# A change to a kernel

A Trainium2 kernel in raw Bass. Each change is traced through the code before it is run; then its result is given, and at the end why.

## The inputs

From the reference program:

~~~python
kernel_name = 'mk_xattn_ffn_d2_seqx_r8_b82d88'
~~~

The reference program's inputs, by name, type and shape:

~~~text
x: float32 [1, 1024, 128]
ctx_1024: float32 [1, 6404, 128]
L0_xattn_ln_m_g: float32 [128]
L0_xattn_ln_m_b: float32 [128]
L0_xattn_ln_l_g: float32 [128]
L0_xattn_ln_l_b: float32 [128]
L0_xattn_Wq: float32 [128, 1024]
L0_xattn_Wkv: float32 [128, 2048]
L0_xattn_Wout: float32 [1024, 128]
L0_ffn_controller: float32 [128, 32, 4]
L0_ffn_f1: float32 [128, 32, 4, 32]
L0_ffn_bias: float32 [32, 4, 32]
L0_ffn_f2: float32 [32, 4, 32, 128]
L1_xattn_w_cq: float32 [128]
L1_xattn_b_cq: float32 []
L1_xattn_w_c: float32 [128]
L1_xattn_b_c: float32 []
L1_xattn_w_q: float32 [128]
L1_xattn_b_q: float32 []
L1_xattn_W_l: float32 [128, 512]
L1_xattn_b_l: float32 [128]
L1_ffn_Wc: float32 [128, 32, 4]
L1_ffn_bc: float32 [32, 4]
L1_ffn_W1: float32 [32, 4, 128, 32]
L1_ffn_b1: float32 [32, 4, 32]
L1_ffn_W2: float32 [32, 4, 128, 32]
L1_ffn_b2: float32 [32, 4, 128]
~~~

## The kernel

This version passes the check below. Parts that the changes do not touch are left out, as marked.

~~~python
from contextlib import ExitStack
import concourse.bass as bass
from concourse import mybir
F32 = mybir.dt.float32
F16 = mybir.dt.float16
BF16 = mybir.dt.bfloat16
ALU = mybir.AluOpType
ACT = mybir.ActivationFunctionType
AX = mybir.AxisListType
P = 128
TOKENS, CONTEXT, D = 1024, 6404, 128
TOKEN_TILES = TOKENS // P
CTX_TILES = CONTEXT // P
CTX_ROWS = CTX_TILES * P
# ... lines 15 to 20 stand in the diff
KEY_COLS = KEY_TILES * P
LATENT_COL = CTX_TILES * P
BANK = 512
K_CHUNKS = -(-KEYS // BANK)
V_GROUPS = -(-KEY_TILES // 8)
VCOLS = 2 * DH + 1
BODY = 14
BODIES = FULL_TILES // BODY
LOOP_TILES = BODY * BODIES
# ... lines 30 to 33 left out
REST_STEPS = TOKEN_TILES // 2
# ... lines 35 to 50 left out
class Scope(ExitStack):
# ... lines 52 to 55 left out
    def sb(self, name, shape, dtype=F32):
        return self.enter_context(self.nc.sbuf_tensor(f"{self.name}_{name}", shape, dtype))
    def ps(self, name, shape, dtype=F32):
        return self.enter_context(self.nc.psum_tensor(f"{self.name}_{name}", shape, dtype))
    def sem(self, name):
        sem = self.nc.alloc_semaphore(name=f"{self.name}_{name}")
# ... lines 62 to 79 left out
def norm_moments(dve, steps, ns, lo, hi, n=P):
# ... lines 81 to 83 left out
    steps.done(dve.tensor_tensor(b, st[0:n, lo:hi, 1], st[0:n, lo:hi, 4], op=ALU.subtract))
# ... lines 85 to 87 left out
    steps.link(dve.tensor_tensor(b, b, b, op=ALU.mult))
    dve.scalar_tensor_tensor(var, b, 0.25, var, ALU.mult, ALU.add).then_inc(ns.var_ready, 1)
def norm_rstd(dve, steps, ns, lo, hi, turn, n=P):
# ... lines 91 to 93 left out
    steps.link(dve.tensor_tensor(a, r, r, op=ALU.mult))
    steps.link(dve.tensor_tensor(a, a, var, op=ALU.mult))
    steps.link(dve.tensor_scalar(a, a, -0.5, 1.5, ALU.mult, ALU.add))
    steps.link(dve.tensor_tensor(r, r, a, op=ALU.mult))
# ... lines 98 to 100 left out
def normalize(dve, out, in_, ns, t, n=P):
    return dve.tensor_scalar(out, in_, ns.mean[0:n, t:t + 1], ns.rstd[0:n, t:t + 1], ALU.subtract, ALU.mult)
# ... lines 103 to 108 left out
def stage_prepare(nc, pers, A):
    sc = Scope(nc, "prep", pers.whole)
    with sc:
        ctx = sc.sb("ctx", [P, CTX_TILES, D])
        tail = sc.sb("tail", [TAIL, D])
        lat = sc.sb("lat", [P, TOKEN_TILES, D])
        wq = sc.sb("wq", [P, HEADS * DH])
        wkv = sc.sb("wkv", [P, 2 * HEADS * DH])
# ... lines 117 to 130 left out
        w_high = sc.sem("w_high")
        w_done = sc.sem("w_done")
        X, kvh, kvl, ident = pers.X, pers.kvh, pers.kvl, pers.ident
        def tiles_of(c):
            return [t for t in range(4 * c, min(4 * c + 4, KEY_TILES))]
        def width(c):
            return min(BANK, KEYS - c * BANK)
        block = sc.enter_context(nc.Block())
        @block.sync
        def _(sp):
            sp.dma_start(X[:, :, :], A["x"][0].rearrange("(t p) d -> p t d", p=P)).then_inc(x_in, 16)
            body = A["ctx"][0, 0:CTX_ROWS, :].rearrange("(p t) d -> p t d", p=P)
            for n in range(CL):
                sp.dma_start(ctx[:, n * PER:(n + 1) * PER, :], body[:, n * PER:(n + 1) * PER, :])\
                  .then_inc(ctx_in[n], 16)
            sp.dma_start(tail[:, :], A["ctx"][0, CTX_ROWS:CONTEXT, :]).then_inc(tail_in, 16)
        @block.scalar
        def _(act):
            for n, v in enumerate((A["ln_m_g"], A["ln_m_b"], A["ln_l_g"], A["ln_l_b"])):
                act.dma_start(gains[:, n:n + 1], column(v)).then_inc(g_in, 16)
            act.dma_start(wkv[:, :], A["wkv"]).then_inc(w_in, 16)
            act.dma_start(wq[:, :], A["wq"]).then_inc(w_in, 16)
            norm_sqrt(act, nx, 0, TOKEN_TILES, 1)
            norm_sqrt(act, nl, 0, TOKEN_TILES, 1)
            for n in range(CL):
                norm_sqrt(act, nk, n * PER, (n + 1) * PER, n + 1)
# ... lines 157 to 167 stand in the diff
                if c >= NF:
                    act.wait_ge(low_ready, c - NF + 1)
                w = width(c)
                parts = []
                for t in tiles_of(c):
                    n = TAIL if t == FULL_TILES else P
                    kind = 2 if CTX_TILES <= t < FULL_TILES else 0
                    o = (t % 4) * P
                    if parts and parts[-1][2] == kind:
                        parts[-1][1] = o + n
                    else:
                        parts.append([o, o + n, kind])
                for o0, o1, kind in parts:
                    g, b = gains[:, kind:kind + 1], gains[:, kind + 1:kind + 2]
# ... lines 182 to 188 left out
        @block.gpsimd
        def _(pool):
            pool.memset(ident[:, :], 0.0).then_inc(zeroed, 1)
# ... lines 192 to 197 stand in the diff
            dve.wait_ge(x_in, 16)
            for t in range(TOKEN_TILES):
                last = dve.bn_stats(nx.stats[:, t, :], X[:, t, :])
# ... lines 201 to 218 left out
            steps.link(dve.bn_stats(nk.stats[0:TAIL, CTX_TILES, :], tail[:, :]))
            norm_moments(dve, steps, nk, CTX_TILES, CTX_TILES + 1, TAIL)
            norm_rstd(dve, steps, nk, 0, CTX_TILES, CL)
            norm_rstd(dve, steps, nk, CTX_TILES, CTX_TILES + 1, CL + 1, TAIL)
            def low_parts(c):
# ... lines 224 to 226 left out
                dve.tensor_tensor(kvl[:, k], full[:, c % NF, 0:width(c)], kvh[:, k], op=ALU.subtract)\
                   .then_inc(low_ready, 1)
            for c in range(K_CHUNKS):
                for t in tiles_of(c):
                    if t < CTX_TILES:
                        i = normalize(dve, ctx[:, t, :], ctx[:, t, :], nk, t)
                    elif t < FULL_TILES:
                        i = normalize(dve, lat[:, t - CTX_TILES, :], lat[:, t - CTX_TILES, :], nl, t - CTX_TILES)
                    else:
                        i = normalize(dve, tail[:, :], tail[:, :], nk, CTX_TILES, TAIL)
                    i.then_inc(tile_ready, 1)
                if c >= 2:
# ... lines 239 to 252 stand in the diff
            for c in range(K_CHUNKS):
                if c >= NF:
                    pe.wait_ge(high_ready, c - NF + 1)
                for t in tiles_of(c):
                    pe.wait_ge(tile_ready, t + 1)
                    n = TAIL if t == FULL_TILES else P
                    src = ctx[:, t, :] if t < CTX_TILES else lat[:, t - CTX_TILES, :] if t < FULL_TILES else tail[:, :]
                    last = pe.transpose(T[c % NF][:, (t % 4) * P:(t % 4) * P + n], src, ident[0:n, 0:n])
                last.then_inc(transposed, 1)
def stage_attention(nc, pers, A):
    sc = Scope(nc, "att", pers.whole)
    with sc:
        kc = sc.sb("kc", [P, 2, KEY_COLS], F16)
        kd = sc.sb("kd", [P, 2, KEY_COLS], F16)
        v = sc.sb("v", [P, 2, KEY_TILES, VCOLS], F16)
# ... lines 268 to 275 left out
        top = sc.sb("top", [P, TOKEN_TILES])
        rden = sc.sb("rden", [P, TOKEN_TILES])
        zeros = sc.sb("zeros", [P, BANK], F16)
        warm = sc.sb("warm", [1, 1])
# ... lines 280 to 291 stand in the diff
        EXP0, NORM0, TAKEN0, REDUCED0 = 1, 1, 2, 2
        def dyn(i, size=1):
            return bass.ds(i, size)
        def kwidth(c):
            return min(BANK, KEYS - c * BANK)
        def bank(c):
# ... lines 298 to 311 stand in the diff
                if c >= 4:
                    pe.wait_ge(k_split, a * K_CHUNKS + c - 3)
                elif not first:
                    pe.wait_ge(k_split, a * K_CHUNKS)
                    pe.wait_ge(exp_done, EXP0 + (a - 1) * KEY_TILES - (1 if c < 2 else 0))
                    pe.wait_ge(max_copied, a * MAX_SLOTS)
                r = kvh[:, c * BANK:c * BANK + kwidth(c)]
                rl = kvl[:, c * BANK:c * BANK + kwidth(c)]
                wh = pers.wk_h[:, dyn(a), :, :].rearrange("p a r d -> p (a r d)")
                wl = pers.wk_l[:, dyn(a), :, :].rearrange("p a r d -> p (a r d)")
                pe.matmul(bank(c), wh, r, start=True, stop=False)
                pe.matmul(bank(c), wh, rl, start=False, stop=False)
                pe.matmul(bank(c), wl, r, start=False, stop=True).then_inc(k_projected, 1)
            def project_v(a, g):
                if g >= 2:
                    pe.wait_ge(v_split, a * V_GROUPS + g - 1)
                else:
                    pe.wait_ge(q_split, a * 4 + 2 * g + 2)
                wh = pers.wv_h[:, dyn(a * DH, DH)]
                wl = pers.wv_l[:, dyn(a * DH, DH)]
                for t in group(g):
                    n = TAIL if t == FULL_TILES else P
                    o = X[0:n, g % 2, (t % 8) * DH:(t % 8 + 1) * DH]
                    th, tl = kvh[:, t * P:t * P + n], kvl[:, t * P:t * P + n]
                    pe.matmul(o, th, wh, start=True, stop=False)
                    pe.matmul(o, th, wl, start=False, stop=False)
                    last = pe.matmul(o, tl, wh, start=False, stop=True)
                last.then_inc(v_projected, 1)
            def project_q(a, i, first):
                if not first:
                    pe.wait_ge(top_placed, a)
                r = kvh[:, LATENT_COL + i * BANK:LATENT_COL + (i + 1) * BANK]
                rl = kvl[:, LATENT_COL + i * BANK:LATENT_COL + (i + 1) * BANK]
                wh = pers.wq_h[:, dyn(a), :, :].rearrange("p a r d -> p (a r d)")
                wl = pers.wq_l[:, dyn(a), :, :].rearrange("p a r d -> p (a r d)")
# ... lines 347 to 363 stand in the diff
                    pe.wait_ge(k_split, (m + 1) * K_CHUNKS)
                    pe.wait_ge(q_split, (m + 1) * 4)
                    pe.wait_ge(v_split, (m + 1) * V_GROUPS)
# ... lines 367 to 374 left out
            def rest_step(m, r):
                if r == 0:
                    pe.wait_ge(max_copied, (m + 1) * MAX_SLOTS)
                else:
                    pe.wait_ge(rest_reduced, m * REST_STEPS + r)
                par = m % 2
                for i in range(2):
                    j = 2 * r + i
                    lhs = qc[:, dyn(par), j * P:(j + 1) * P].rearrange("p a q -> p (a q)")
                    rhs = kc[:, dyn(par), REST_COL:KEYS].rearrange("p a q -> p (a q)")
                    last = pe.matmul(X[:, i, 0:REST], lhs, rhs, start=True, stop=True)
                last.then_inc(rest_scored, 1)
            def spread_top(m):
                pe.wait_ge(top_ready, m + 1)
                for j in range(TOKEN_TILES):
                    o = X[DH:P, j // 4, (j % 4) * P:(j % 4 + 1) * P]
                    last = pe.matmul(o, top[:, j:j + 1].to_broadcast([P, DH]), ident[:, :], start=True, stop=True)
                last.then_inc(top_spread, 1)
            def score(b, t, tile, after_projection):
                if after_projection is None:
                    pe.wait_ge(exp_done, EXP0 + b * KEY_TILES + tile - 1)
                elif after_projection:
                    pe.wait_ge(k_split, (b + 2) * K_CHUNKS)
                else:
                    pe.wait_ge(exp_done, EXP0 + b * KEY_TILES)
                par = b % 2
                st = S[t % 2]
                for lhs, rhs, start in ((kc, qc, True), (kd, qd, False)):
# ... lines 403 to 409 left out
            def apply_high(b, t, tile, n=P):
                par = b % 2
                high = v[0:n, dyn(par), dyn(tile), 0:DH + 1].rearrange("p a t c -> p (a t c)")
                low = v[0:n, dyn(par), dyn(tile), DH + 1:VCOLS].rearrange("p a t c -> p (a t c)")
                pe.wait_ge(exp_done, EXP0 + b * KEY_TILES + tile + 1)
                if n < P:
                    wait_on_zeros()
                for j in range(TOKEN_TILES):
                    w = prob[t % 2][0:n, :].bitcast(BF16)[:, 2 * j * P + 1:2 * (j + 1) * P:2]
                    o = (j % 4) * (DH + 1)
                    pe.matmul(O[:, j // 4, o:o + DH + 1], w, high, start=False, stop=False, skip_group_check=True)
                    pe.matmul(O[:, j // 4, o:o + DH], w, low, start=False, stop=False, skip_group_check=True)
            def apply_low(b, t, tile, n=P):
                high = v[0:n, dyn(b % 2), dyn(tile), 0:DH + 1].rearrange("p a t c -> p (a t c)")
                pe.wait_ge(prob_split, b * KEY_TILES + tile + 1)
                if n < P:
                    wait_on_zeros()
                for j in range(TOKEN_TILES):
                    w = prob_low[t % 2][0:n, j * P:(j + 1) * P]
                    o = (j % 4) * (DH + 1)
                    last = pe.matmul(O[:, j // 4, o:o + DH + 1], w, high, start=False, stop=True,
                                     skip_group_check=True)
                last.then_inc(applied, 1)
            def attend(b, with_max):
                m = b + 1
                pe.wait_ge(top_placed, b + 1)
                pe.wait_ge(normalized, NORM0 + b)
# ... lines 437 to 444 stand in the diff
                    apply_high(b, t, tile)
                    if with_max:
                        max_slot(m, slot[0], slot[1], slot[2], ready)
                    apply_low(b, t, tile)
                    score(b, t, tile + 2, None)
                for u in range(BODY):
                    tile_step(u, u, (u // MAX_CHUNKS, u % MAX_CHUNKS, u), u == 0)
# ... lines 452 to 458 stand in the diff
                        rest_step(m, t - LOOP_TILES)
# ... lines 460 to 485 stand in the diff
                        act.activation(o, bank(n), ACT.Copy).then_inc(k_high, 1)
                    elif what == "q":
                        act.wait_ge(q_projected, a * 2 + n + 1)
                        o = qc[:, dyn(par), n * BANK:(n + 1) * BANK].rearrange("p a q -> p (a q)")
                        act.activation(o, X[:, n, :], ACT.Copy).then_inc(q_high, 1)
                    elif what == "v":
                        copy_v(a, n)
                    elif what == "top":
                        place_top(a - 1)
            def copy_v(a, n):
                par = a % 2
                act.wait_ge(v_projected, a * V_GROUPS + n + 1)
                whole = [t for t in group(n) if t < FULL_TILES]
                w = len(whole)
                o = v[:, dyn(par), whole[0]:whole[0] + w, 0:DH].rearrange("p a t c -> p (a t) c")
                last = act.activation(o, X[:, n % 2, 0:w * DH].rearrange("p (t c) -> p t c", c=DH), ACT.Copy)
                if w < len(group(n)):
                    o = v[0:TAIL, dyn(par), FULL_TILES, 0:DH].rearrange("p a c -> p (a c)")
                    last = act.activation(o, X[0:TAIL, n % 2, w * DH:(w + 1) * DH], ACT.Copy)
                last.then_inc(v_high, 1)
            def place_top(m):
                act.wait_ge(top_spread, m + 1)
                o = qd[DH:P, dyn(m % 2), :].rearrange("p a q -> p (a q)")
                act.activation(o, X[DH:P, :, :].rearrange("p a q -> p (a q)"), ACT.Copy, scale=-1.0, bias=LIFT)\
                   .then_inc(top_placed, 1)
            def copy_slot(m, j, half, c, slot, banks=X):
# ... lines 512 to 518 left out
                act.activation(o[:, :], banks[:, :, :].rearrange("p a q -> p (a q)"), ACT.Copy).then_inc(max_copied, 1)
            def exp(b, t, tile, n=P):
                act.wait_ge(scored, b * KEY_TILES + tile + 1)
                if t >= 2:
                    act.wait_ge(applied, b * KEY_TILES + tile - 1)
# ... lines 524 to 531 stand in the diff
                    if with_max:
                        copy_slot(m, u // MAX_CHUNKS, u // MAX_CHUNKS, u % MAX_CHUNKS, u)
                with act.Fori(1, BODIES) as jj:
                    for u in range(BODY):
                        exp(b, BODY + u + 1, jj * BODY + u + 1)
                        if with_max:
                            copy_slot(m, jj * 2 + u // MAX_CHUNKS, u // MAX_CHUNKS, u % MAX_CHUNKS, jj * BODY + u)
                for t in range(LOOP_TILES + 1, KEY_TILES):
# ... lines 540 to 556 stand in the diff
            def split_k(a, c):
                par = a % 2
                dve.wait_ge(k_high, a * K_CHUNKS + c + 1)
                k = slice(c * BANK, c * BANK + kwidth(c))
                o = kd[0:DH, dyn(par), k].rearrange("p a q -> p (a q)")
                h = kc[0:DH, dyn(par), k].rearrange("p a q -> p (a q)")
                dve.tensor_tensor(o, bank(c)[0:DH, :], h, op=ALU.subtract).then_inc(k_split, 1)
            def split_v(a, g):
                par = a % 2
                dve.wait_ge(v_high, a * V_GROUPS + g + 1)
                whole = [t for t in group(g) if t < FULL_TILES]
# ... lines 568 to 572 left out
                last = dve.tensor_tensor(o, x, h, op=ALU.subtract)
                if n < len(group(g)):
                    o = v[0:TAIL, dyn(par), FULL_TILES, DH + 1:VCOLS].rearrange("p a c -> p (a c)")
                    h = v[0:TAIL, dyn(par), FULL_TILES, 0:DH].rearrange("p a c -> p (a c)")
                    last = dve.tensor_tensor(o, X[0:TAIL, g % 2, n * DH:(n + 1) * DH], h, op=ALU.subtract)
                last.then_inc(v_split, 1)
            def split_q(a, i):
                par = a % 2
                dve.wait_ge(q_high, a * 2 + i + 1)
                k = slice(i * BANK, (i + 1) * BANK)
                top_half = qc[0:DH, dyn(par), k].rearrange("p a q -> p (a q)")
# ... lines 584 to 596 stand in the diff
                        split_v(a, n)
            def take_slot(m, j, half, c, slot, fold=True):
                dve.wait_ge(max_copied, m * MAX_SLOTS + slot + 1)
# ... lines 600 to 605 left out
                if c == MAX_CHUNKS - 1 and fold:
                    fold_tile(m, j, half)
            def fold_tile(m, j, half):
                r = running[half]
                dve.wait_ge(max_taken, (m * TOKEN_TILES + j + 1) * (MAX_CHUNKS - 1) + TAKEN0)
                dve.tensor_tensor(r[:, 0:BANK], r[:, 0:BANK], r[:, BANK:2 * BANK], op=ALU.max).then_inc(folded, 1)
                dve.wait_ge(folded, m * TOKEN_TILES + j + 1)
                dve.tensor_reduce(loop_max[:, dyn(j)], r[:, 0:BANK], axis=AX.X, op=ALU.max).then_inc(max_reduced, 1)
            def rest_step(m, r):
                dve.wait_ge(rest_scored, m * REST_STEPS + r + 1)
                dve.tensor_reduce(rest_max[:, 2 * r:2 * r + 2], X[:, :, 0:REST], axis=AX.X, op=ALU.max)\
                   .then_inc(rest_reduced, 1)
            def finish_max(m):
                dve.wait_ge(rest_reduced, (m + 1) * REST_STEPS)
                dve.wait_ge(max_reduced, (m + 1) * TOKEN_TILES + REDUCED0)
                dve.tensor_tensor(top[:, :], loop_max[:, :], rest_max[:, :], op=ALU.max).then_inc(top_ready, 1)
            def split(b, t, tile, n=P):
                dve.wait_ge(exp_done, EXP0 + b * KEY_TILES + tile + 1)
                p = prob[t % 2][0:n, :]
                dve.tensor_tensor(prob_low[t % 2][0:n, :], p, p.bitcast(BF16)[:, 1:2 * TOKENS:2], op=ALU.subtract)\
                   .then_inc(prob_split, 1)
            def take_before(m, jj, u, fold=True):
                if u:
                    take_slot(m, jj * 2 + (u - 1) // MAX_CHUNKS, (u - 1) // MAX_CHUNKS, (u - 1) % MAX_CHUNKS,
                              jj * BODY + u - 1)
                else:
# ... lines 632 to 639 stand in the diff
                        take_before(m, 0, u)
                with dve.Fori(1, BODIES) as jj:
                    for u in range(BODY):
# ... lines 643 to 656 stand in the diff
                dve.reciprocal(r, sums[:, :, :, DH]).then_inc(inverted, 1)
                dve.wait_ge(inverted, b + 1)
                for i in range(2):
                    o = att[:, 4 * i:4 * i + 4, dyn(b * DH, DH)]
                    last = dve.tensor_tensor(o, sums[:, i, :, 0:DH], spread_columns(rden[:, 4 * i:4 * i + 4], DH),
# ... lines 662 to 691 stand in the diff
    with sc:
        wout = sc.sb("w", [P, KT, D])
        att_t = [sc.sb(f"att_t{n}", [P, KT, P]) for n in range(2)]
# ... lines 695 to 698 left out
        X, att, ident = pers.X, pers.att, pers.ident
        block = sc.enter_context(nc.Block())
        @block.sync
        def _(sp):
            sp.dma_start(wout[:, :, :], A["wout"].rearrange("(k p) d -> p k d", p=P)).then_inc(w_in, 16)
        @block.tensor
        def _(pe):
# ... lines 706 to 731 left out
        @block.scalar
        def _(act):
            for j in range(TOKEN_TILES):
                o, i = copy(act, j, 0)
                act.activation(o, i, ACT.Copy).then_inc(front_copied, 1)
        @block.vector
        def _(dve):
            for j in range(TOKEN_TILES + 1):
                if j < TOKEN_TILES:
                    o, i = copy(dve, j, 1)
                    dve.tensor_copy(o, i).then_inc(back_copied, 1)
                if j >= 1:
                    dve.wait_ge(multiplied, j)
                    dve.tensor_tensor(X[:, j - 1, :], Y[(j - 1) % 2][:, :], X[:, j - 1, :], op=ALU.add)\
                       .then_inc(added, 1)
def stage_experts(nc, pers, A, name, layer, out=None):
    sc = Scope(nc, name, pers.whole)
    second = layer == 1
    W = P // GROUP
    with sc:
# ... lines 752 to 768 left out
        if second:
# ... lines 770 to 775 left out
        names = ("control_in up_in down_in bias_in tie_ready vec normalized transposed copied scored picked "
                 "pick_transposed pick_copied took took_copied up_done hidden_zeroed biased_ready hidden_front hidden_back bias_transposed "
                 "bias_copied down_transposed down_copied down_done down_read result_transposed result_copied "
                 "returned added stored").split()
        s = {x: sc.sem(x) for x in names}
        X, ident = pers.X, pers.ident
        block = sc.enter_context(nc.Block())
        @block.sync
        def _(sp):
            sp.dma_start(control[:, :], A["control"].rearrange("d e s -> d (e s)")).then_inc(s["control_in"], 16)
            if second:
                sp.dma_start(control_bias[:, :], A["control_bias"].rearrange("e (s one) -> (e s) one", one=1))\
                  .then_inc(s["control_in"], 16)
                sp.dma_start(up[:, :, :], A["up"].rearrange("e s d f -> d (e s) f")).then_inc(s["up_in"], 16)
            else:
                sp.dma_start(up[:, :, :], A["up"].rearrange("d e s f -> d (e s) f")).then_inc(s["up_in"], 16)
            if out is not None:
                view = out[0].rearrange("(t p) d -> p t d", p=P)
                for i in range(2):
                    sp.wait_ge(s["added"], i + 1)
                    sp.dma_start(view[:, 4 * i:4 * i + 4, :], X[:, 4 * i:4 * i + 4, :]).then_inc(s["stored"], 16)
                sp.wait_ge(s["stored"], 32)
        @block.gpsimd
        def _(pool):
            for t in range(GROUP):
                last = pool.memset(tie[:, t:t + 1], t * TIE_STEP)
            last.then_inc(s["tie_ready"], 1)
            pool.memset(hidden[:, :, :, :], 0.0).then_inc(s["hidden_zeroed"], 1)
        @block.scalar
        def _(act):
            act.dma_start(up_bias[:, :], A["up_bias"].rearrange("e s f -> e (s f)")).then_inc(s["bias_in"], 16)
            if second:
# ... lines 808 to 813 left out
            for i in range(2):
                act.wait_ge(s["transposed"], i + 1)
                act.activation(n_t[:, i * BANK:(i + 1) * BANK], B[i][:, :], ACT.Copy).then_inc(s["copied"], 1)
            act.wait_ge(s["bias_transposed"], 1)
            act.activation(up_bias_t[:, :], B[6][:, 0:EXPERTS], ACT.Copy).then_inc(s["bias_copied"], 1)
            if second:
                for k in range(EXPERTS // W):
                    act.wait_ge(s["down_transposed"], k + 1)
                    act.activation(down[:, 4 * k:4 * k + 4, :], B[6 + k % 2][:, :].rearrange("p (e d) -> p e d", d=D),
                                   ACT.Copy).then_inc(s["down_copied"], 1)
            for i in range(2):
                act.wait_ge(s["pick_transposed"], i + 1)
                act.activation(pick[:, 4 * i:4 * i + 4, :], B[i][:, :].rearrange("p (t c) -> p t c", c=ES), ACT.Copy)\
# ... lines 827 to 833 left out
            for k in range(EXPERTS // W):
                act.wait_ge(s["down_done"], k + 1)
                act.activation(result_t[:, k * 4 * SETS:(k + 1) * 4 * SETS, :],
                               B[k % 4][:, :].rearrange("p (c g) -> p c g", g=GROUPS), ACT.Copy)\
                   .then_inc(s["down_read"], 1)
        @block.vector
        def _(dve):
# ... lines 841 to 849 left out
            if second:
# ... lines 851 to 853 left out
            for i in range(2):
                dve.wait_ge(s["scored"], i + 1)
                g = slice(i * H, (i + 1) * H)
                bias = control_bias[:, 0:1] if second else 0.0
# ... lines 858 to 880 left out
            for k in range(GROUPS // 4):
# ... lines 882 to 884 left out
                if second:
# ... lines 886 to 896 left out
        @block.tensor
        def _(pe):
# ... lines 899 to 903 left out
            pe.wait_ge(s["control_in"], 32 if second else 16)
# ... lines 905 to 908 left out
            pe.wait_ge(s["bias_in"], 32 if second else 16)
            pe.transpose(B[6][:, 0:EXPERTS], up_bias[:, :], ident[0:EXPERTS, 0:EXPERTS]).then_inc(s["bias_transposed"], 1)
            if second:
# ... lines 912 to 946 left out
            if second:
# ... lines 948 to 974 left out
def stage_cross(nc, pers, A):
# ... lines 976 to 982 left out
    with sc:
        ctx = sc.sb("ctx", [P, CTX_TILES, D])
        tail = sc.sb("tail", [TAIL, D])
# ... lines 986 to 1001 left out
        top = sc.sb("top", [P, TOKEN_TILES])
# ... lines 1003 to 1025 left out
        names = ("ctx_in tail_in w_in bl_in vec normalized transposed copied m_ready m_high m_split q_transposed "
                 "q_high q_split rows_high rows_split scored stored max_ready exponents probs_t probs_high probs_split "
                 "applied applied_read ready_ones wl_transposed wl_copied level_done level_ready row_ready "
                 "row_taken one_ready spread spread_read weights_ready summed summed_read c2q_ready c2q_transposed "
                 "c2q_copied factors projected added").split()
        s = {x: sc.sem(x) for x in names}
        X, ident = pers.X, pers.ident
        block = sc.enter_context(nc.Block())
        def width(k):
            return min(BANK, CONTEXT - k * BANK)
        def tiles_of(k):
            return list(range(4 * k, min(4 * k + 4, QT)))
        def rows(t):
            return TAIL if t == CTX_TILES else P
        def spans(k):
            whole = len([t for t in tiles_of(k) if t < CTX_TILES])
            out = [(0, whole * P, P)] if whole else []
            if CTX_TILES in tiles_of(k):
                out.append((whole * P, (whole + 1) * P, TAIL))
# ... lines 1045 to 1049 left out
        @block.sync
        def _(sp):
            sp.dma_start(ctx[:, :, :], A["ctx"][0, 0:CTX_ROWS, :].rearrange("(p t) d -> p t d", p=P)).then_inc(s["ctx_in"], 16)
            sp.dma_start(tail[:, :], A["ctx"][0, CTX_ROWS:CONTEXT, :]).then_inc(s["tail_in"], 16)
        @block.gpsimd
        def _(pool):
            pool.memset(ones[:, :], 1.0).then_inc(s["ready_ones"], 1)
        @block.scalar
        def _(act):
# ... lines 1059 to 1065 left out
            for i in range(2):
                act.wait_ge(s["transposed"], i + 1)
                act.activation(c_t[:, i * BANK:(i + 1) * BANK], B[i][:, :], ACT.Copy).then_inc(s["copied"], 1)
            act.wait_ge(s["m_ready"], 1)
            act.activation(m_h[:, :], m_t[:, :], ACT.Copy).then_inc(s["m_high"], 1)
            act.wait_ge(s["ctx_in"], 16)
            act.wait_ge(s["tail_in"], 16)
            act.activation(ctx_h[0:TAIL, CTX_TILES, :], tail[:, :], ACT.Copy).then_inc(s["rows_high"], 1)
            for k in range(QC):
                act.wait_ge(s["q_transposed"], k + 1)
                act.activation(q_h[:, k * BANK:k * BANK + width(k)], B[2 + k % 4][:, 0:width(k)], ACT.Copy)\
                   .then_inc(s["q_high"], 1)
                t = slice(4 * k, min(4 * k + 4, CTX_TILES))
                act.activation(ctx_h[:, t, :], ctx[:, t, :], ACT.Copy).then_inc(s["rows_high"], 1)
            act.wait_ge(s["wl_transposed"], 1)
            act.activation(wl_t[:, :, :].rearrange("p k o -> p (k o)"), B[6][:, :], ACT.Copy).then_inc(s["wl_copied"], 1)
# ... lines 1082 to 1087 left out
            for i in range(TOKEN_TILES):
                for k in range(QC):
# ... lines 1090 to 1097 left out
                    for lo, hi, n in spans(k):
                        last = act.activation(pt_h[0:n, x, lo:hi], B[3 + (i * QC + k) % 3][0:n, lo:hi], ACT.Copy)
# ... lines 1100 to 1102 left out
            for i in range(2):
                act.wait_ge(s["c2q_transposed"], i + 1)
                act.activation(c2q_t[:, i * BANK:(i + 1) * BANK], B[i][:, :], ACT.Copy).then_inc(s["c2q_copied"], 1)
        @block.vector
        def _(dve):
# ... lines 1108 to 1122 left out
            dve.tensor_tensor(m_l[:, :], m_t[:, :], m_h[:, :], op=ALU.subtract).then_inc(s["m_split"], 1)
            dve.wait_ge(s["rows_high"], 1)
            dve.tensor_tensor(ctx_l[0:TAIL, CTX_TILES, :], tail[:, :], ctx_h[0:TAIL, CTX_TILES, :], op=ALU.subtract)\
               .then_inc(s["rows_split"], 1)
            for k in range(QC):
                dve.wait_ge(s["q_high"], k + 1)
                r = slice(k * BANK, k * BANK + width(k))
                dve.tensor_tensor(q_l[:, r], B[2 + k % 4][:, 0:width(k)], q_h[:, r], op=ALU.subtract)\
                   .then_inc(s["q_split"], 1)
                dve.wait_ge(s["rows_high"], k + 2)
                t = slice(4 * k, min(4 * k + 4, CTX_TILES))
                dve.tensor_tensor(ctx_l[:, t, :], ctx[:, t, :], ctx_h[:, t, :], op=ALU.subtract)\
# ... lines 1135 to 1144 left out
            def tile_max(i):
                dve.wait_ge(s["stored"], (i + 1) * QC)
                steps.link(dve.tensor_reduce(top[:, i:i + 1], chunk_max[:, :], axis=AX.X, op=ALU.max))
                dve.tensor_scalar(neg_top[:, i:i + 1], top[:, i:i + 1], -1.0, None, ALU.mult).then_inc(s["max_ready"], 1)
            def split_chunk(i, k):
                x = i * QC + k
                dve.wait_ge(s["probs_high"], x + 1)
                for lo, hi, n in spans(k):
                    last = dve.tensor_tensor(pt_l[0:n, x % NPT, lo:hi], B[3 + x % 3][0:n, lo:hi],
                                             pt_h[0:n, x % NPT, lo:hi], op=ALU.subtract)
# ... lines 1155 to 1175 left out
            steps.link(dve.tensor_tensor(level[:, :], level[:, :], top[:, :], op=ALU.add))
# ... lines 1177 to 1197 left out
        @block.tensor
        def _(pe):
# ... lines 1200 to 1214 left out
            for k in range(QC):
                if k >= 4:
                    pe.wait_ge(s["q_split"], k - 3)
# ... lines 1218 to 1223 left out
            pe.wait_ge(s["q_split"], QC)
# ... lines 1225 to 1298 left out
        self.X = sc.sb("X", [P, TOKEN_TILES, D])
        self.ident = sc.sb("ident", [P, P])
        self.banks = sc.ps("banks", [P, 8, BANK])
def for_attention(pers, sc):
    pers.kvh = sc.sb("kvh", [P, KEYS], F16)
    pers.kvl = sc.sb("kvl", [P, KEYS], F16)
    pers.wk_h = sc.sb("wk_h", [P, HEADS, 2, DH], F16)
    pers.wk_l = sc.sb("wk_l", [P, HEADS, 2, DH], F16)
    pers.wq_h = sc.sb("wq_h", [P, HEADS, 2, DH], F16)
    pers.wq_l = sc.sb("wq_l", [P, HEADS, 2, DH], F16)
    pers.wv_h = sc.sb("wv_h", [P, HEADS * DH], F16)
    pers.wv_l = sc.sb("wv_l", [P, HEADS * DH], F16)
    pers.att = sc.sb("att", [P, TOKEN_TILES, HEADS * DH])
def build(nc, a, out):
    attention = dict(x=a["x"], ctx=a["ctx_1024"], ln_m_g=a["L0_xattn_ln_m_g"], ln_m_b=a["L0_xattn_ln_m_b"],
                     ln_l_g=a["L0_xattn_ln_l_g"], ln_l_b=a["L0_xattn_ln_l_b"], wq=a["L0_xattn_Wq"],
                     wkv=a["L0_xattn_Wkv"], wout=a["L0_xattn_Wout"])
# ... lines 1316 to 1323 left out
        pers = Persistent(whole)
# ... lines 1325 to 1338 left out
def kernel(**inputs):
# ... lines 1340 to 1345 left out
    for name in _INS:
# ... lines 1347 to 1350 left out
        args[name] = nc.dram_tensor(f"in_{name}", a.shape, _mybir.dt.from_np(a.dtype), kind="ExternalInput").ap()
    out = nc.dram_tensor("out", (1, TOKENS, D), F32, kind="ExternalOutput").ap()
# ... lines 1353 to 1355 left out
~~~

## The check

Each version is built for the chip and then run in the instruction-level simulator with its race detector on. The run must end, and the outputs must be finite and agree with the reference within bounds. A version can fail by a data race, a semaphore race, a deadlock, NaN or inf, wrong values, a read of memory that it has not written, or a refusal by the build. The simulator fills memory that was never written with NaN and refuses most reads of bytes that still belong to an earlier tile.

## Change 1, to the kernel above

~~~diff
--- before.py
+++ after.py
@@ -15,6 +15,7 @@
 TAIL = CONTEXT - CTX_ROWS
 EPS = 1e-5
 HEADS, DH = 16, 64
+INNER = HEADS * DH
 KEYS = CONTEXT + TOKENS
 FULL_TILES = CTX_TILES + TOKEN_TILES
 KEY_TILES = FULL_TILES + 1
@@ -157,11 +158,11 @@
             norm_sqrt(act, nk, CTX_TILES, CTX_TILES + 1, CL + 1, TAIL)
             act.wait_ge(w_in, 32)
             for r in range(2):
-                act.activation(pers.wk_h[:, :, r, :], wkv[:, 0:1024].rearrange("p (h d) -> p h d", d=DH), ACT.Copy)\
+                act.activation(pers.wk_h[:, :, r, :], wkv[:, 0:INNER].rearrange("p (h d) -> p h d", d=DH), ACT.Copy)\
                    .then_inc(w_high, 1)
                 act.activation(pers.wq_h[:, :, r, :], wq[:, :].rearrange("p (h d) -> p h d", d=DH), ACT.Copy)\
                    .then_inc(w_high, 1)
-            act.activation(pers.wv_h[:, :], wkv[:, 1024:2048], ACT.Copy).then_inc(w_high, 1)
+            act.activation(pers.wv_h[:, :], wkv[:, INNER:2 * INNER], ACT.Copy).then_inc(w_high, 1)
             act.wait_ge(g_in, 64)
             for c in range(K_CHUNKS):
                 act.wait_ge(transposed, c + 1)
@@ -192,6 +193,14 @@
             pool.wait_ge(zeroed, 1)
             pool.affine_select(out=ident[:, :], in_=ident[:, :], compare_op=ALU.not_equal, fill=1.0, base=0,
                                pattern=[[-1, P]], channel_multiplier=1).then_inc(ident_ready, 1)
+            pool.wait_ge(w_high, 5)
+            for r in range(2):
+                pool.tensor_tensor(pers.wk_l[:, :, r, :], wkv[:, 0:INNER].rearrange("p (h d) -> p h d", d=DH),
+                                   pers.wk_h[:, :, r, :], op=ALU.subtract).then_inc(w_done, 1)
+                pool.tensor_tensor(pers.wq_l[:, :, r, :], wq[:, :].rearrange("p (h d) -> p h d", d=DH),
+                                   pers.wq_h[:, :, r, :], op=ALU.subtract).then_inc(w_done, 1)
+            pool.tensor_tensor(pers.wv_l[:, :], wkv[:, INNER:2 * INNER], pers.wv_h[:, :], op=ALU.subtract)\
+                .then_inc(w_done, 1)
         @block.vector
         def _(dve):
             steps = Steps(dve, vec)
@@ -239,14 +248,6 @@
                     low_parts(c - 2)
             low_parts(K_CHUNKS - 2)
             low_parts(K_CHUNKS - 1)
-            dve.wait_ge(w_high, 5)
-            for r in range(2):
-                dve.tensor_tensor(pers.wk_l[:, :, r, :], wkv[:, 0:1024].rearrange("p (h d) -> p h d", d=DH),
-                                  pers.wk_h[:, :, r, :], op=ALU.subtract).then_inc(w_done, 1)
-                dve.tensor_tensor(pers.wq_l[:, :, r, :], wq[:, :].rearrange("p (h d) -> p h d", d=DH),
-                                  pers.wq_h[:, :, r, :], op=ALU.subtract).then_inc(w_done, 1)
-            dve.tensor_tensor(pers.wv_l[:, :], wkv[:, 1024:2048], pers.wv_h[:, :], op=ALU.subtract)\
-               .then_inc(w_done, 1)
         @block.tensor
         def _(pe):
             pe.wait_ge(ident_ready, 1)
@@ -280,12 +281,13 @@
         S = [pers.banks[:, 2 * n:2 * n + 2, :].rearrange("p b q -> p (b q)") for n in range(2)]
         X = pers.banks[:, 4:6, :]
         O = pers.banks[:, 6:8, :]
+        FIRST, SECOND, INNER_HEAD, AFTER_LAST = "first", "second", "inner", "after last"
         SLOT_BANKS = [X, pers.banks[:, 0:2, :]]
-        names = ("k_projected k_high k_split v_projected v_high v_split q_projected q_high q_split constants "
+        names = ("k_projected k_high k_split v_projected v_high v_split q_projected q_high q_split constants filled "
                  "scored exp_done prob_split applied max_scored max_copied max_taken folded max_reduced rest_scored "
                  "rest_reduced top_ready top_spread top_placed inverted normalized").split()
         s = {n: sc.sem(n) for n in names}
-        (k_projected, k_high, k_split, v_projected, v_high, v_split, q_projected, q_high, q_split, constants,
+        (k_projected, k_high, k_split, v_projected, v_high, v_split, q_projected, q_high, q_split, constants, filled,
          scored, exp_done, prob_split, applied, max_scored, max_copied, max_taken, folded, max_reduced, rest_scored,
          rest_reduced, top_ready, top_spread, top_placed, inverted, normalized) = (s[n] for n in names)
         kvh, kvl, ident, att = pers.kvh, pers.kvl, pers.ident, pers.att
@@ -298,14 +300,32 @@
             return S[1 - c % 4 // 2][:, (c % 2) * BANK:(c % 2) * BANK + kwidth(c)]
         def group(g):
             return list(range(8 * g, min(8 * g + 8, KEY_TILES)))
-        def projection_order(first):
-            order = [] if first else [("rest", REST_STEPS - 1)]
-            order += [("k", c) for c in range(3)] + ([] if first else [("top", 0)])
-            order += [("k", 3), ("k", 4), ("k", 5), ("q", 0), ("q", 1), ("k", 6), ("k", 7)]
-            for c in range(8, K_CHUNKS):
-                order += [("k", c), ("v", c - 8)]
-            return order + ([("v", V_GROUPS - 1)] if first else [])
+        def between_heads(kind):
+            first, last = kind == FIRST, kind == AFTER_LAST
+            after = kind in (INNER_HEAD, AFTER_LAST)
+            def k(*chunks):
+                return [] if last else [("k", c) for c in chunks]
+            def if_after(what):
+                return [(what, 0)] if after else []
+            def if_max(*steps):
+                return [] if first else list(steps)
+            r = REST_STEPS - 1
+            order = if_after("tail_split") + if_max(("rest_product", r - 1), ("rest", r - 1)) + if_after("fold") + k(0)
+            order += if_max(("rest", r), ("finish", 0)) + k(1) + if_max(("rest_product", r))
+            order += if_after("tail_high") + k(2) + if_after("tail_low") + k(3) + if_max(("top", 0)) + k(4, 5)
+            order += if_after("norm")
+            if not last:
+                order += [("q", 0), ("q", 1)] + k(6, 7)
+                for c in range(8, K_CHUNKS - 1):
+                    order += k(c) + [("v", c - 8)]
+                order += k(K_CHUNKS - 1) + [("v", g) for g in range(K_CHUNKS - 9, V_GROUPS)]
+            return order
         block = sc.enter_context(nc.Block())
+        @block.gpsimd
+        def _(pool):
+            pool.memset(kd[DH:P, :, :], 1.0 / DH).then_inc(filled, 1)
+            pool.wait_ge(filled, 1)
+            pool.memset(v[:, :, :, DH:DH + 1], 1.0).then_inc(filled, 1)
         @block.tensor
         def _(pe):
             def project_k(a, c, first):
@@ -347,17 +367,21 @@
                 pe.matmul(X[:, i, :], wh, r, start=True, stop=False)
                 pe.matmul(X[:, i, :], wh, rl, start=False, stop=False)
                 pe.matmul(X[:, i, :], wl, r, start=False, stop=True).then_inc(q_projected, 1)
-            def project(a, first=False):
-                for what, n in projection_order(first):
+            def project(a, kind):
+                for what, n in between_heads(kind):
                     if what == "k":
-                        project_k(a, n, first)
-                    elif what == "rest":
+                        project_k(a, n, kind == FIRST)
+                    elif what == "rest_product":
                         rest_step(a - 1, n)
                     elif what == "top":
                         spread_top(a - 1)
+                    elif what == "tail_high":
+                        apply_high(a - 2, FULL_TILES, FULL_TILES, TAIL)
+                    elif what == "tail_low":
+                        apply_low(a - 2, FULL_TILES, FULL_TILES, TAIL)
                     elif what == "q":
-                        project_q(a, n, first)
-                    else:
+                        project_q(a, n, kind == FIRST)
+                    elif what == "v":
                         project_v(a, n)
             def max_slot(m, j, c, slot, ready, banks=X, lead=0):
                 if ready:
@@ -437,8 +461,6 @@
                 for i in range(2):
                     pe.matmul(O[:, i, :], zeros[:, 0:P], zeros[:, :], start=True, stop=False, skip_group_check=True)
                 score(b, 0, 0, with_max)
-                if with_max:
-                    project_v(m, V_GROUPS - 1)
                 score(b, 1, 1, with_max)
                 pe.wait_ge(v_split, (b + 1) * V_GROUPS)
                 def tile_step(t, tile, slot, ready):
@@ -452,7 +474,7 @@
                 with pe.Fori(1, BODIES) as jj:
                     for u in range(BODY):
                         tile_step(u, jj * BODY + u, (jj * 2 + u // MAX_CHUNKS, u % MAX_CHUNKS, jj * BODY + u), False)
-                for t in range(LOOP_TILES, KEY_TILES):
+                for t in range(LOOP_TILES, FULL_TILES if with_max else KEY_TILES):
                     n = TAIL if t == FULL_TILES else P
                     apply_high(b, t, t, n)
                     if with_max:
@@ -460,26 +482,28 @@
                     apply_low(b, t, t, n)
                     if t + 2 < KEY_TILES:
                         score(b, t, t + 2, None)
-            pe.wait_ge(constants, 5)
-            project(0, first=True)
+            pe.wait_ge(constants, 3)
+            project(0, FIRST)
             for u in range(BODY):
                 max_slot(0, u // MAX_CHUNKS, u % MAX_CHUNKS, u, u < 2, SLOT_BANKS[u % 2], 1)
             with pe.Fori(1, BODIES) as jj:
                 for u in range(BODY):
                     max_slot(0, jj * 2 + u // MAX_CHUNKS, u % MAX_CHUNKS, jj * BODY + u, False, SLOT_BANKS[u % 2], 1)
-            for r in range(REST_STEPS - 1):
+            for r in range(REST_STEPS - 2):
                 rest_step(0, r)
-            with pe.Fori(0, HEADS - 1) as h:
-                project(h + 1)
+            pe.wait_ge(filled, 2)
+            project(1, SECOND)
+            attend(0, True)
+            with pe.Fori(1, HEADS - 1) as h:
+                project(h + 1, INNER_HEAD)
                 attend(h, True)
-            rest_step(HEADS - 1, REST_STEPS - 1)
-            spread_top(HEADS - 1)
+            project(HEADS, AFTER_LAST)
             attend(HEADS - 1, False)
         @block.scalar
         def _(act):
-            def project(a, first=False):
+            def project(a, kind):
                 par = a % 2
-                for what, n in projection_order(first):
+                for what, n in between_heads(kind):
                     if what == "k":
                         act.wait_ge(k_projected, a * K_CHUNKS + n + 1)
                         o = kc[:, dyn(par), n * BANK:n * BANK + kwidth(n)].rearrange("p a q -> p (a q)")
@@ -524,8 +548,6 @@
                 act.activation(prob[t % 2][0:n, :], S[t % 2][0:n, :], ACT.Exp, scale=SCALE).then_inc(exp_done, 1)
             def attend(b, with_max):
                 m = b + 1
-                if with_max:
-                    copy_v(m, V_GROUPS - 1)
                 exp(b, 0, 0)
                 for u in range(BODY):
                     exp(b, u + 1, u + 1)
@@ -540,17 +562,19 @@
                     exp(b, t, t, TAIL if t == FULL_TILES else P)
             act.wait_ge(constants, 1)
             act.activation(warm[:, :], zeros[0:1, 0:1], ACT.Exp).then_inc(exp_done, 1)
-            project(0, first=True)
+            project(0, FIRST)
             for u in range(BODY):
                 copy_slot(0, u // MAX_CHUNKS, u // MAX_CHUNKS, u % MAX_CHUNKS, u, SLOT_BANKS[u % 2])
             with act.Fori(1, BODIES) as jj:
                 for u in range(BODY):
                     copy_slot(0, jj * 2 + u // MAX_CHUNKS, u // MAX_CHUNKS, u % MAX_CHUNKS, jj * BODY + u,
                               SLOT_BANKS[u % 2])
-            with act.Fori(0, HEADS - 1) as h:
-                project(h + 1)
+            project(1, SECOND)
+            attend(0, True)
+            with act.Fori(1, HEADS - 1) as h:
+                project(h + 1, INNER_HEAD)
                 attend(h, True)
-            place_top(HEADS - 1)
+            project(HEADS, AFTER_LAST)
             attend(HEADS - 1, False)
         @block.vector
         def _(dve):
@@ -584,13 +608,20 @@
                 low_half = qc[DH:P, dyn(par), k].rearrange("p a q -> p (a q)")
                 dve.tensor_copy(qd[0:DH, dyn(par), k].rearrange("p a q -> p (a q)"), top_half).then_inc(q_split, 1)
                 dve.tensor_tensor(low_half, X[DH:P, i, :], low_half, op=ALU.subtract).then_inc(q_split, 1)
-            def project(a, first=False):
-                for what, n in projection_order(first):
+            def project(a, kind):
+                for what, n in between_heads(kind):
                     if what == "k":
                         split_k(a, n)
                     elif what == "rest":
                         rest_step(a - 1, n)
+                    elif what == "fold":
+                        fold_tile(a - 1, TOKEN_TILES - 1, 1)
+                    elif what == "finish":
                         finish_max(a - 1)
+                    elif what == "tail_split":
+                        split(a - 2, FULL_TILES, FULL_TILES, TAIL)
+                    elif what == "norm":
+                        normalize_head(a - 2)
                     elif what == "q":
                         split_q(a, n)
                     elif what == "v":
@@ -632,8 +663,6 @@
                     take_slot(m, jj * 2 - 1, 1, MAX_CHUNKS - 1, jj * BODY - 1, fold)
             def attend(b, with_max):
                 m = b + 1
-                if with_max:
-                    split_v(m, V_GROUPS - 1)
                 for u in range(BODY):
                     split(b, u, u)
                     if with_max and u:
@@ -643,14 +672,13 @@
                         split(b, u, jj * BODY + u)
                         if with_max:
                             take_before(m, jj, u)
-                for t in range(LOOP_TILES, KEY_TILES):
+                for t in range(LOOP_TILES, FULL_TILES if with_max else KEY_TILES):
                     split(b, t, t, TAIL if t == FULL_TILES else P)
                     if with_max:
                         if t == LOOP_TILES:
                             take_before(m, BODIES, 0, fold=False)
                         rest_step(m, t - LOOP_TILES)
-                if with_max:
-                    fold_tile(m, TOKEN_TILES - 1, 1)
+            def normalize_head(b):
                 dve.wait_ge(applied, (b + 1) * KEY_TILES)
                 sums = O[:, :, 0:4 * (DH + 1)].rearrange("p b (j c) -> p b j c", c=DH + 1)
                 r = rden[:, :].rearrange("p (b j) -> p b j", b=2)
@@ -662,30 +690,30 @@
                                              op=ALU.mult)
                 last.then_inc(normalized, 1)
             dve.memset(zeros[:, :], 0.0).then_inc(constants, 1)
-            dve.memset(kd[DH:P, :, :], 1.0 / DH).then_inc(constants, 1)
             dve.memset(kd[0:DH, :, KEYS:KEY_COLS], 0.0).then_inc(constants, 1)
             dve.memset(kc[:, :, KEYS:KEY_COLS], 0.0).then_inc(constants, 1)
-            dve.memset(v[:, :, :, DH:DH + 1], 1.0).then_inc(constants, 1)
             dve.memset(top[:, 0:1], 0.0).then_inc(normalized, NORM0)
             dve.memset(top[:, 1:2], 0.0).then_inc(max_taken, TAKEN0)
             dve.memset(top[:, 2:3], 0.0).then_inc(max_reduced, REDUCED0)
             dve.wait_ge(normalized, 1)
             dve.wait_ge(max_taken, TAKEN0)
             dve.wait_ge(max_reduced, REDUCED0)
-            project(0, first=True)
+            project(0, FIRST)
             for u in range(BODY):
                 take_slot(0, u // MAX_CHUNKS, u // MAX_CHUNKS, u % MAX_CHUNKS, u)
             with dve.Fori(1, BODIES) as jj:
                 for u in range(BODY):
                     take_slot(0, jj * 2 + u // MAX_CHUNKS, u // MAX_CHUNKS, u % MAX_CHUNKS, jj * BODY + u)
-            for r in range(REST_STEPS - 1):
+            for r in range(REST_STEPS - 2):
                 rest_step(0, r)
-            with dve.Fori(0, HEADS - 1) as h:
-                project(h + 1)
+            project(1, SECOND)
+            attend(0, True)
+            with dve.Fori(1, HEADS - 1) as h:
+                project(h + 1, INNER_HEAD)
                 attend(h, True)
-            rest_step(HEADS - 1, REST_STEPS - 1)
-            finish_max(HEADS - 1)
+            project(HEADS, AFTER_LAST)
             attend(HEADS - 1, False)
+            normalize_head(HEADS - 1)
 def stage_attention_out(nc, pers, A):
     sc = Scope(nc, "wout", pers.whole)
     KT = HEADS * DH // P
~~~

### Trace

1. The hunks, in order.
- Adds `INNER = HEADS * DH` = 1024. The ACT slices of `wkv` use it.
- Prep: the five low-weight subtractions move from DVE to `pool`, touching `wk_l`, `wq_l`, `wv_l`, `w_high` and `w_done`.
- Attention: new semaphore `filled`. `projection_order` becomes `between_heads(kind)`. A gpsimd block now fills `kd[DH:P]` and the ones column of `v`.
- PE: `project` gains rest products and the tail tile of head a-2. `attend` loses group 7 of V and, with a maximum pass, tile 58. `constants` is awaited at 3. Head 0 is peeled.
- ACT: `copy_v(m, 7)` leaves `attend`; head 0 is peeled; `project(HEADS, AFTER_LAST)` is added.
- DVE: the tail split, fold and normalization move into `project`, where finish becomes a step of its own. `normalize_head` becomes a function, two memsets leave, and the initial rest loop runs to `REST_STEPS - 2`.

2. Numbers: CTX_TILES 50, TAIL 4, KEYS 7428, FULL_TILES 58, KEY_TILES 59, K_CHUNKS 15 (last width 260), V_GROUPS 8, LOOP_TILES 56, REST_STEPS 4. `wkv[:, 0:INNER]` and `wkv[:, INNER:2 * INNER]` name the same columns as before.

3. Prep on `pool`. `pool.wait_ge(w_high, 5)` matches 2 + 2 + 1 ACT increments. ACT itself passed `act.wait_ge(w_in, 32)`, so `wkv` and `wq` have landed. All operands are in SBUF, and the Trainium skill bars GpSimd only from PSUM. Are any of the five operations dependent on one another across Q7 cores? No: each reads `wkv` or `wq` and a high part made by ACT, and writes its own low part. `w_done` still receives five increments. ACT does not wait for pool before its weight copies, so no cycle arises. The readers are in the next stage's block.

4. Pool fills. `kd[DH:P, :, :]` is written, then `pool.wait_ge(filled, 1)`, then `v[..., DH:DH+1]`; both are counted by 2. The first printed readers are `score` and `apply_high` of head 0, after `pe.wait_ge(filled, 2)`. Does the first maximum pass read `kd`? The body of `max_slot` is mostly left out; the printed `rest_step` uses only `kc` and `qc`, and `qd[DH:P]`, which pairs with the filled rows of `kd`, is first placed in `project(1)`. Can ACT's `copy_v(0, ...)` overlap the pool memset of `v`? In time, yes, since `filled` is not awaited there. In bytes, no: ACT writes 0:DH, DVE writes DH+1:VCOLS, pool writes only element DH. The remaining DVE memset of `kd` uses partitions 0:64, pool 64:128.

5. `constants` gets three increments: `zeros`, `kd[0:DH]`, `kc`. `pe.wait_ge(constants, 3)` covers all. ACT's wait of 1 is met by `zeros`, the first on DVE's in-order queue.

6. The order for INNER_HEAD, argument a:
- PE: rest product 2, k0, k1, rest product 3, tail_high, k2, tail_low, k3, top, k4, k5, q0, q1, k6, k7, k8/v0 to k13/v5, k14, v6, v7.
- ACT: k0 to k3, top, k4, k5, q, and so on.
- DVE: tail_split, rest 2, fold, k0, rest 3, finish, k1 to k5, norm, q, and so on.
`range(K_CHUNKS - 9, V_GROUPS)` gives 6 and 7, so all eight groups occur once. Removing group 7 from `attend` on PE, ACT and DVE matches.

7. Does DVE's rest 3 placed before k1 lock against PE? Rest 3 waits for product 3, which PE issues after k1. `project_k(a, 1)` waits for `k_split` at a*15, all of the previous head, plus `exp_done` and `max_copied` counts already due. Product 3 waits for `rest_reduced` at m*4+3, supplied by DVE's rest 2. PE's tail_low waits for `prob_split` (b+1)*59, supplied by DVE's first step. `spread_top` waits for `top_ready`, from finish; k4 waits for one split of this head. Norm waits for `applied` (b+1)*59, signalled by tail_low, long before. No cycle.

8. Rest counts. Initially r = 0, 1, then SECOND supplies 2 and 3. In `attend(b, True)`, t = 56, 57 supply 0 and 1 for m = b+1; the next `project(b+2)` supplies 2 and 3 with a-1 = b+1. `finish_max` expects (m+1)*4, which is met. SECOND has no fold because the opening pass folds every tile by the default `fold=True`. Later passes skip the last one by `fold=False`, and "fold" supplies it with m = a-1 before finish.

9. PSUM on the S banks. k0 and k1 use S[1], banks 2 and 3; tile 57 was there, and the wait for 1+(a-1)*59-1 covers its exponential. Tile 58 is in S[0]; k2 waits for the full count. ACT may therefore read banks 0 and 1 while PE writes 2 and 3, which are different banks. `score` for tile 58 is still issued, at t = 56.

10. PSUM on X and O. X: product 2 waits for reduction 1, product 3 for reduction 2, the spread for `top_ready` after reduction 3, q0 for `top_placed` a. v0 waits for `q_split` a*4+2. v6 and v7 wait for `v_split` a*8+5 and +6. The next maximum slots wait for all eight groups. O: the tail adds to banks 6 and 7 while k2 writes bank 0, so no `first_mm` of k touches O. DVE reads O after `applied`. The next zeroing waits for `normalized` at NORM0+b.

11. Tail operands have the parity of a: is v[a%2] overwritten too early? `copy_v(a, 0)` waits for `v_projected`, from a matmul after tail_low; the Trainium skill's TensorE page says MATMULs complete in program order. `kc[a%2]` is overwritten by ACT after its own exp(58) awaited `scored`; `kd[a%2]` by DVE after tail_split awaited `exp_done`. `prob[0]` is next written by exp(a-1, 0), which has no `applied` wait, but does wait for a score that PE issues after tail_low. Tail_low had awaited the split, so both readers are finished.

12. Trips. h = 1: `project(2)` ends head 0, b = 0, and `attend(1)` needs `normalized` 2, met. h = 7: ends head 6, attends 7. h = 14: ends head 13. Then `project(16, AFTER_LAST)` ends head 14, finishes the maximum of 15 and places it. `attend(15, False)` runs t = 56 to 58, with `normalized` at 16 already reached. `score(15, 0)` waits for 1+15*59 exponentials, all of head 14. `normalize_head(15)` is last. Indices a-2 = h-1 stay in 0..13, so `dyn(b * DH, DH)` starts at 832 at most.

13. `fold_tile` now follows rest 2. `running[1]` is next written by ACT's copy of the following pass, behind its wait on `max_reduced`; `loop_max` is read only after `max_reduced` (m+1)*8+2.

14. Left out: the body of `wait_on_zeros`, called now between k1 and k2, and most of `max_slot`. Nothing printed makes them fail.

15. Weighing: the riskiest new access is the deferred tail's read of `prob[0]` and v[a%2] while the next head is being projected. The PE order, tail_low before `project_v` and before the next `score`, closes it. Residual risk lies in unseen lines and in extra register expressions for h-1. The forecast is a pass.

Verdict before the run: it passes the check (chance of passing: 86 in 100).

### Result

The version passed the check.

## Why change 1 passed

A near version failed with a data race:

~~~text
RaceCondition: Single-core race (core 0)
READ(att_running1) without proper synchronization with prior op WRITE(att_running1) which is DVE instruction #329, but this READ is only synchronized with DVE instructions through #325.
Prior Instruction I-8384 : DVE TensorTensor wait:S[att_max_taken]>=50 out=[dt.bfloat16@att_running1_set:[[1024, 128], [1, 512]]] in=[dt.bfloat16@att_running1_set:[[1024, 128], [1, 512]], dt.bfloat16@att_running1_set+512:[[1024, 128], [1, 512]]] op=AluOpType.max  update:S[att_folded]++1
[cut]
~~~

From that version to this one (the hunks that bear on the fault; 4 others are left out):

~~~diff
--- before.py
+++ after.py
@@ -304,21 +304,21 @@
             first, last = kind == FIRST, kind == AFTER_LAST
             after = kind in (INNER_HEAD, AFTER_LAST)
-            k = [] if last else [("k", c) for c in range(K_CHUNKS)]
-            order = [("tail_split", 0)] if after else []
-            order += k[0:2]
-            order += [("tail_high", 0)] if after else []
-            order += [] if first else [("rest", REST_STEPS - 2), ("fold", 0)]
-            order += k[2:3]
-            order += [("tail_low", 0)] if after else []
-            order += k[3:5]
-            order += [] if first else [("rest", REST_STEPS - 1), ("finish", 0)]
-            order += k[5:6]
-            order += [] if first else [("top", 0)]
-            order += [("norm", 0)] if after else []
+            def k(*chunks):
+                return [] if last else [("k", c) for c in chunks]
+            def if_after(what):
+                return [(what, 0)] if after else []
+            def if_max(*steps):
+                return [] if first else list(steps)
+            r = REST_STEPS - 1
+            order = if_after("tail_split") + if_max(("rest_product", r - 1), ("rest", r - 1)) + if_after("fold") + k(0)
+            order += if_max(("rest", r), ("finish", 0)) + k(1) + if_max(("rest_product", r))
+            order += if_after("tail_high") + k(2) + if_after("tail_low") + k(3) + if_max(("top", 0)) + k(4, 5)
+            order += if_after("norm")
             if not last:
-                order += k[6:8] + [("q", 0), ("q", 1)]
-                for c in range(8, K_CHUNKS):
-                    order += [k[c], ("v", c - 8)]
-            return order + ([("v", V_GROUPS - 1)] if first else [])
+                order += [("q", 0), ("q", 1)] + k(6, 7)
+                for c in range(8, K_CHUNKS - 1):
+                    order += k(c) + [("v", c - 8)]
+                order += k(K_CHUNKS - 1) + [("v", g) for g in range(K_CHUNKS - 9, V_GROUPS)]
+            return order
         block = sc.enter_context(nc.Block())
         @block.gpsimd
~~~

The easiest place to break was the fold of the last token tile, now moved between heads. Every fold must happen exactly once per maximum pass, because `dve.wait_ge(folded, m * TOKEN_TILES + j + 1)` counts folds. The opening pass calls `take_slot` with the default `fold=True`, so it folds all eight tiles of m = 0. Later passes skip the last fold with `fold=False` and owe one. `if_after("fold")` emits it for INNER_HEAD and AFTER_LAST only, and SECOND gets none.

The near version emitted `("fold", 0)` whenever the kind was not FIRST, so SECOND folded m = 0, j = 7 a second time. The message fits: `wait:S[att_max_taken]>=50` is (0 * 8 + 7 + 1) * 6 + 2, with MAX_CHUNKS = 7 inferred from two tiles per body of 14. The extra fold's `folded` wait is for 8, which the real folds had already supplied, so the read behind it is not ordered after the new write. The reader is likely the `tensor_reduce`; the message as printed does not name it. The rule comes from the code's counts and the message. The Trainium skill agrees that a same-engine read-after-write needs a semaphore. `folded` and `max_reduced` would also run one ahead afterwards (not run).

On a chip. No chip run of this version is shown, and a pass in the simulator leaves that open.

The trace in hindsight. The forecast was right. Step 8 decided it: "SECOND has no fold because the opening pass folds every tile" is exactly what the near version's race turns on. Step 12 is false in one place: "with `normalized` at 16 already reached". `project(HEADS, AFTER_LAST)` emits norm after top, so PE may arrive at `pe.wait_ge(normalized, NORM0 + b)`, 1 + 15 = 16, before `normalize_head(14)` has finished; the wait itself gives the order. Step 14 is incomplete where it puts `wait_on_zeros` "between k1 and k2": tail_high calls it there, but tail_low calls it again between k2 and k3. The other recounted numbers hold. The pass settles, for the simulator only, the doubts step 14 left open about `wait_on_zeros` and the unseen part of `max_slot`, and the register expressions for h - 1. Step 4 leaned on that mostly unseen `max_slot` for the claim about `kd`.

To carry over. When a deferred step is moved into a schedule shared by peeled and looped iterations, check for each kind that the preceding pass left that step undone, since a step done twice waits for an absolute count that was already reached, and its extra increment lets later waits pass too early.
